# A change to a kernel

A Trainium2 kernel in raw Bass. Each change is traced through the code before it is run; then its result is given, and at the end why.

## The inputs

From the reference program:

~~~python
kernel_name = 'mk_flamingo_gated_d1_seqx_r4_1c551d'
~~~

The reference program's inputs, by name, type and shape:

~~~text
x: float32 [32, 128, 256]
ctx_768: float32 [32, 128, 192]
g_xattn: float32 [1]
g_ffn: float32 [1]
L0_xattn_Wq: float32 [256, 1024]
L0_xattn_Wk: float32 [192, 1024]
L0_xattn_Wv: float32 [192, 1024]
L0_xattn_Wo: float32 [1024, 256]
L0_xattn_bo: float32 [256]
L0_ffn_gate_w: float32 [8, 256]
L0_ffn_fc1_w: float32 [8, 1024, 256]
L0_ffn_fc1_b: float32 [8, 1, 1024]
L0_ffn_fc2_w: float32 [8, 1024, 256]
L0_ffn_fc2_b: float32 [8, 1, 256]
~~~

## The kernel

This version passes the check below. Parts that the changes do not touch are left out, as marked.

~~~python
import concourse.bass as bass
from concourse import mybir
from contextlib import ExitStack
P = 128
B, S, D, DE = 32, 128, 256, 192
HEADS, DH = 16, 64
INNER = HEADS * DH
E, H = 8, 1024
N = B * S
CAP = 2 * ((N + E - 1) // E)
EPS = 1e-5
SCALE = 1.0 / 8.0
GB = 4
NG = B // GB
TOK = GB * S
NP = HEADS // 2
DK = D // P
# ... lines 18 to 20 left out
EH = CAP // P
W = D + 2
# ... lines 23 to 25 left out
LINE_UP = 64 // 4
def pass_gate(eng, sem):
    eng.sem_inc(sem, 1)
class Route:
    def __init__(self, sb, tag, nb, u32):
        self.nb = nb
        self.logits, self.top, self.topi = sb(f"logits{tag}", [P, nb, E]), sb(f"top{tag}", [P, nb, E]), sb(f"topi{tag}", [P, nb, E], u32)
        self.choice, self.gdiff = sb(f"choice{tag}", [P, 2, nb]), sb(f"gdiff{tag}", [P, nb])
        self.mask, self.before = sb(f"mask{tag}", [P, 2, nb + 1, E]), sb(f"before{tag}", [P, 2, nb + 1, E])
        self.place, self.loc = sb(f"place{tag}", [P, 3, nb, E]), sb(f"loc{tag}", [P, 3, nb])
        self.late, self.slot = sb(f"late{tag}", [P, 2, nb]), sb(f"slot{tag}", [P, 2, nb])
        self.slots = sb(f"slots{tag}", [P, 2, nb], u32)
class Steps:
    def __init__(self, eng, sem):
        self.eng, self.sem, self.base, self.n = eng, sem, 0, 0
    def mark(self, ins):
        ins.then_inc(self.sem, 1)
        self.n += 1
        return self.n
    def after(self, n=None):
        self.eng.wait_ge(self.sem, self.base + (self.n if n is None else n))
    def enter(self, base):
        self.base, self.n = base, 0
# ... lines 49 to 55 stand in the diff
    g, j = divmod(u, NP)
    if g == 0:
        return ["GC"] if j == 5 else []
    return MISC.get(j, [])
def gated_block(nc, x, ctxT, g_x, g_f, wq, wk, wv, wo, bo, gateT, fc1T, fc1b, fc2, fc2b, out):
    f32 = mybir.dt.float32
    disp = nc.dram_tensor("disp", [E * CAP, W], f32, kind="Internal").ap()
    weights = nc.dram_tensor("weights", [2, 2, TOK, P], f32, kind="Internal").ap()
    x_v = x.rearrange("b p d -> p b d")
    out_v = out.rearrange("b p d -> p b d")
    out_rows = out.rearrange("b p d -> (b p) d")
    with ExitStack() as keep:
        def sem(name):
            return keep.enter_context(nc.semaphore(name))
        fixed = keep.enter_context(nc.sbuf_tensor("fixed", [P, W + 2], f32))
        blank, tanh_g = fixed[:, 0:W], fixed[:, W:W + 2]
        taken = keep.enter_context(nc.sbuf_tensor("taken", [P, 2, 2, E], f32))
        ident = keep.enter_context(nc.sbuf_tensor("ident", [P, P], f32))
        first = keep.enter_context(nc.sbuf_tensor("first", [P, E, EH], f32))
        keep.enter_context(nc.sbuf_tensor("round_up", [P, ROUND_UP], f32))
        w1_raw = keep.enter_context(nc.sbuf_tensor("w1_raw", [P, DK, H], f32))
        w2_raw = keep.enter_context(nc.sbuf_tensor("w2_raw", [P, HK, D], f32))
        w1_split = [keep.enter_context(nc.sbuf_tensor(f"w1_split{n}", [P, DK, H], mybir.dt.float32r)) for n in range(2)]
        w2_split = [keep.enter_context(nc.sbuf_tensor(f"w2_split{n}", [P, HK, D], mybir.dt.float32r)) for n in range(2)]
        s_e0_lo = sem("e0_lo")
        shared = (s_e0_lo, first, blank, taken, tanh_g, ident, w1_raw, w2_raw, w1_split, w2_split)
        block = keep.enter_context(nc.Block())
        with ExitStack() as ctx:
            attention(nc, ctx, block, sem, x_v, out_v, disp, weights, ctxT, g_x, g_f, wq, wk, wv, wo, bo, gateT, fc1T, fc2, shared)
        with ExitStack() as ctx:
            experts(nc, ctx, block, sem, out_rows, disp, fc1T, fc1b, fc2, fc2b, shared)
# ... lines 87 to 96 left out
def attention(nc, ctx, block, sem, x_v, out_v, disp, weights, ctxT, g_x, g_f, wq, wk, wv, wo, bo, gateT, fc1T, fc2, shared):
# ... lines 98 to 101 left out
    s_e0_lo, first, blank, taken, tanh_g, ident, w1_raw, w2_raw, w1_split, w2_split = shared
    (wq_h, wq_l), (wo_h, wo_l) = w1_split, w2_split
    blocks = [w1_raw[:, par, :].rearrange("p (h t) -> p h t", h=2) for par in range(2)]
# ... lines 105 to 109 left out
    xT_h, xT_l = sb("xT_h", [P, DK, TOK], f32r), sb("xT_l", [P, DK, TOK], f32r)
    c_h, c_l, c_d, c_t = ([sb(f"{n}{par}", [P, TOK], f32r) for par in range(2)] for n in ("c_h", "c_l", "c_d", "c_t"))
    c_raw = sb("c_raw", [P, 2, TOK])
# ... lines 113 to 115 left out
    rows = sb("rows", [P, 3, GB, D])
    xn, xr, x1 = (rows[:, n] for n in range(3))
    flat_rows = rows.rearrange("p a b d -> p a (b d)")
    q_sb, k_sb = sb("q_sb", [P, TOK]), [sb(f"k_sb{par}", [P, TOK]) for par in range(2)]
    pT = sb("pT", [P, 2, TOK])
    sb("line_up", [P, LINE_UP])
    aT_h, aT_l = sb("aT_h", [P, NP, TOK], f32r), sb("aT_l", [P, NP, TOK], f32r)
    packed = sb("packed", [P, GB, W])
    flat_packed = packed.rearrange("p b w -> p (b w)")
    packed_last = [c_raw.rearrange("p a t -> p (a t)")[:, 0:2 * W].rearrange("p (b w) -> p b w", b=2), packed[:, 0:2, :]]
    wv_raw, wk_raw = [work[:, 0:INNER], flat_rows[:, 1]], [flat_rows[:, 2], flat_packed[:, 0:INNER]]
    tri, ones, iota = (sb(n, [P, P]) for n in ("tri", "ones", "iota"))
    bias_o = sb("bias_o", [P, D])
# ... lines 129 to 144 left out
    def ps(name):
        return ctx.enter_context(nc.psum_tensor(name, [P, TOK], f32))
    key_bank, value_bank, query_bank, out_bank = ps("key_bank"), ps("value_bank"), ps("query_bank"), ps("out_bank")
    score = [ps("score0"), ps("score1")]
    probT = [ps("probT0"), ps("probT1")]
    (
        s_consts, s_wo_in, s_c_in, s_x_in, s_xr_in, s_small_in, s_w_hi,
        s_w_lo, s_tanh, s_bias_o, s_blank, s_q_ready, s_k_ready, s_v_ready, s_s_ready, s_pt_ready,
        s_av_ready, s_o_ready, s_xt_ready, s_lg_ready, s_pr_ready, s_packed, s_f_ready, s_at_hi,
        s_f_hi, s_q_done, s_k_done, s_v_done, s_pt_done0, s_pt_done1, s_at_split, s_f_split, s_negmax,
        s_exp, s_p_ready, s_o_done, s_xa_done, s_xb_done, s_lg_done, s_pr_done, s_first_done, s_stats1,
        s_rstd1, s_xn_ready, s_stats2, s_rstd2, s_xn2_ready, s_mask_ready, s_gdiff, s_gexp,
        s_slot_ready, s_blank_out, s_disp, s_disp_done, s_c_ready, s_xr_ready, s_x1_out, s_w_rest,
        s_dve_self, s_pool_self, s_dve_gate, s_pool_gate, s_e0_in, s_c0_hi, s_e0_hi, s_gc_ready, s_gc_done,
        s_shift, s_shift2, s_before, s_lt_ready, s_lt_done, s_second, s_minus_mean, s_pair_in, s_beat, s_probs_out,
    ) = (sem("a_" + name) for name in (
        "consts", "wo_in", "c_in", "x_in", "xr_in", "small_in", "w_hi",
        "w_lo", "tanh", "bias_o", "blank", "q_ready", "k_ready", "v_ready", "s_ready", "pt_ready",
        "av_ready", "o_ready", "xt_ready", "lg_ready", "pr_ready", "packed", "f_ready", "at_hi",
        "f_hi", "q_done", "k_done", "v_done", "pt_done0", "pt_done1", "at_split", "f_split", "negmax",
        "exp", "p_ready", "o_done", "xa_done", "xb_done", "lg_done", "pr_done", "first_done", "stats1",
        "rstd1", "xn_ready", "stats2", "rstd2", "xn2_ready", "mask_ready", "gdiff", "gexp",
        "slot_ready", "blank_out", "disp", "disp_done", "c_ready", "xr_ready", "x1_out", "w_rest",
        "dve_self", "pool_self", "dve_gate", "pool_gate", "e0_in", "c0_hi", "e0_hi", "gc_ready", "gc_done",
        "shift", "shift2", "before", "lt_ready", "lt_done", "second", "minus_mean", "pair_in", "beat", "probs_out",
    ))
    s_store = [sem(f"a_store{hh}") for hh in range(2)]
    s_blocks = [[sem(f"a_blocks{hh}{par}") for par in range(2)] for hh in range(2)]
    s_wv_in, s_wq_in, s_wk_in = ([sem(f"a_{n}_in{half}") for half in range(2)] for n in ("wv", "wq", "wk"))
    def misc_done(kind, g):
        return {
            "O0": (s_o_done, 2 * g - 1), "O1": (s_o_done, 2 * g), "XA": (s_xa_done, g), "XB": (s_xb_done, g),
            "LT": (s_lt_done, g), "LX": (s_lg_done, g), "PR": (s_pr_done, g), "GC": (s_gc_done, 1),
        }[kind]
    def query_bank_free(u):
        kinds = misc_of(u - 1) if u else []
        return misc_done(kinds[0], (u - 1) // NP) if kinds else (s_q_done, u)
    def last_bank(b):
        return (query_bank, value_bank, score[0], score[1])[b]
    def attended_bank(w):
        return key_bank if w == STEPS - 1 else out_bank
    @block.sync
    def _(sp):
        def load_x(g, dst, done_sem):
            sp.dma_start(rows[:, dst], x_v[:, bass.ds(g * GB, GB), :]).then_inc(done_sem, 16)
        def load_ctx(g):
            cols = bass.ds(g * TOK, TOK)
            sp.dma_start(c_raw[:, 0, :], ctxT[0:P, cols]).then_inc(s_c_in, 16)
            sp.dma_start(c_raw[0:R2, 1, :], ctxT[P:DE, cols]).then_inc(s_c_in, 16)
            sp.dma_start(c_raw[R2:P, 1, :], ctxT[P:DE, cols]).then_inc(s_c_in, 16)
        load_x(0, 0, s_x_in)
        load_ctx(0)
        def load_kv(w, dst, half, done_sem):
            cols = slice(half * HALF, (half + 1) * HALF)
# ... lines 199 to 201 left out
        for half in range(2):
            cols = slice(half * HALF, (half + 1) * HALF)
            load_kv(wv, wv_raw[half], half, s_wv_in[half])
            if half == 0:
                sp.dma_start(w1_raw[:, :, 0:P], wq[:, 0:P].rearrange("(k p) n -> p k n", p=P)).then_inc(s_pair_in, 16)
                sp.dma_start(wk_raw[0][:, 0:P], wk[0:P, 0:P]).then_inc(s_pair_in, 16)
                sp.dma_start(wk_raw[0][0:R2, HALF:HALF + P], wk[P:DE, 0:P]).then_inc(s_pair_in, 16)
                sp.dma_start(wk_raw[0][R2:P, HALF:HALF + P], wk[P:DE, 0:P]).then_inc(s_pair_in, 16)
                pair_cols = slice(P, HALF)
                sp.dma_start(w1_raw[:, :, pair_cols], wq[:, pair_cols].rearrange("(k p) n -> p k n", p=P)).then_inc(s_wq_in[0], 16)
                sp.dma_start(wk_raw[0][:, P:HALF], wk[0:P, pair_cols]).then_inc(s_wk_in[0], 16)
                sp.dma_start(wk_raw[0][0:R2, HALF + P:INNER], wk[P:DE, pair_cols]).then_inc(s_wk_in[0], 16)
                sp.dma_start(wk_raw[0][R2:P, HALF + P:INNER], wk[P:DE, pair_cols]).then_inc(s_wk_in[0], 16)
            else:
                sp.dma_start(w1_raw[:, :, cols], wq[:, cols].rearrange("(k p) n -> p k n", p=P)).then_inc(s_wq_in[1], 16)
                load_kv(wk, wk_raw[1], 1, s_wk_in[1])
        for k, (src, n) in enumerate(((g_x, 0), (g_f, 1))):
            sp.dma_start(tanh_g[:, n:n + 1], src.rearrange("(o n) -> o n", o=1).to_broadcast([P, 1])).then_inc(s_small_in, 16)
        sp.dma_start(bias_o[:, :], bo.rearrange("(o n) -> o n", o=1).to_broadcast([P, D])).then_inc(s_small_in, 16)
        sp.dma_start(gate_sb[:, :, :], gateT.rearrange("(k p) e -> p k e", p=P)).then_inc(s_small_in, 16)
        sp.dma_start(w2_raw[:, :, :], wo.rearrange("(j p) n -> p j n", p=P)).then_inc(s_wo_in, 16)
        def bounce(w):
            for hh in range(2):
                sp.wait_ge(s_p_ready, 2 * w + hh + 1)
                if w > 1:
                    sp.wait_ge((s_pt_done0, s_pt_done1)[hh], w - 1)
                sp.dma_start(weights[w % 2, hh].rearrange("(b p) k -> p b k", p=P),
                             probs[w % 2][:, hh * GB:(hh + 1) * GB, :]).then_inc(s_store[hh], 16)
            for hh in range(2):
                sp.wait_ge(s_store[hh], 16 * (w + 1))
                sp.sem_inc(s_probs_out, 1)
                for q in range(P // SQ):
                    sp.dma_start(blocks[w % 2][q * SQ:(q + 1) * SQ, hh, :].rearrange("s (t d) -> s t d", d=SQ),
                                 weights[w % 2, hh][:, q * SQ:(q + 1) * SQ].rearrange("(t s) d -> s t d", s=SQ)).then_inc(
                                     s_blocks[hh][w % 2], 16)
        def step(u):
            g, j = divmod(u, NP)
            if u == 1:
                sp.wait_ge(s_w_lo, 3)
# ... lines 241 to 269 stand in the diff
        sp.wait_ge(s_c_ready, 1)
        load_ctx(1)
        for u in range(STEPS):
            step(u)
        for done in (s_pt_done0, s_pt_done1):
            sp.wait_ge(done, BOUNCED)
        load_first_layer(sp, fc1T, 0, w1_raw, s_e0_in)
        store(NG - 1, NG + 1)
        sp.wait_ge(s_x1_out, 16 * NG)
        sp.wait_ge(s_disp_done, NG + 1)
        sp.wait_ge(s_x_in, 16 * NG)
        sp.wait_ge(s_c_in, 48 * NG)
    @block.gpsimd
    def _(pool):
        me = Steps(pool, s_pool_self)
        me.mark(nc.gpsimd.memset(ident[:, :], 0.0))
        me.mark(nc.gpsimd.memset(tri[:, :], 1.0))
        nc.gpsimd.memset(ones[:, :], 1.0)
        nc.gpsimd.memset(lower_half[:, :], 0.0)
        nc.gpsimd.memset(mhalf[:, :], -0.5)
        for r in (route, *halves):
            nc.gpsimd.memset(r.mask[:, :, :, :], 0.0)
            nc.gpsimd.memset(r.before[:, :, :, :], 0.0)
# ... lines 293 to 303 left out
        nc.gpsimd.memset(blank[:, 0:D], 0.0)
        nc.gpsimd.memset(blank[:, D:D + 1], float(N))
        nc.gpsimd.memset(blank[:, D + 1:W], 0.0).then_inc(s_blank, 1)
        me.mark(nc.gpsimd.iota(token[:, :], pattern=[[P, GB]], base=-TOK, channel_multiplier=1,
                               allow_small_or_imprecise_dtypes=True))
        me.after()
        pool.sem_inc(s_consts, 1)
        def copy(out_, in_):
            return nc.gpsimd.tensor_scalar(out_, in_, 1.0, 0.0, ALU.mult, ALU.add)
        def rstd(var_mv, var, r, ready, value, out_sem, b=slice(0, GB)):
# ... lines 314 to 333 left out
        def split(pieces):
# ... lines 335 to 343 left out
            pool.sem_inc(s_w_rest, 1)
        cols, whole = slice(HALF, INNER), slice(0, P)
        pool.wait_ge(s_w_lo, 4)
        pool.wait_ge(s_wv_in[1], 48)
        split([(wv_h[:, cols], wv_l[:, cols], wv_raw[1][:, 0:HALF], whole), (wv_d[:, cols], wv_e[:, cols], wv_raw[1][:, HALF:INNER], slice(R2, P))])
# ... lines 349 to 351 left out
        split([(wk_h[:, cols], wk_l[:, cols], wk_raw[1][:, 0:HALF], whole), (wk_d[:, cols], wk_e[:, cols], wk_raw[1][:, HALF:INNER], slice(0, R2))])
        pool.wait_ge(s_wo_in, 16)
        split([(wo_h[:, j, :], wo_l[:, j, :], w2_raw[:, j, :], whole) for j in range(NP)])
        def add_bias(g):
            pool.wait_ge(s_xr_in, 16 * g)
# ... lines 357 to 360 left out
        def next_tokens():
            pass_gate(pool, s_pool_gate)
            me.mark(nc.gpsimd.tensor_scalar(token[:, :], token[:, :], float(TOK), None, ALU.add))
            me.after()
            pass_gate(pool, s_pool_gate)
        def row_ready(n):
            pool.wait_ge(s_xn2_ready, n)
            pool.wait_ge(s_gexp, n)
            pool.wait_ge(s_slot_ready, n)
            pool.wait_ge(s_packed, n)
            pass_gate(pool, s_pool_gate)
        def scatter(slots, rows_, j, b, landed=s_disp):
            pool.indirect_dma_start(
                out=disp[:, :], out_offset=bass.IndirectOffsetOnAxis(ap=slots[:, j, b:b + 1], axis=0),
                in_=rows_[:, b, :], in_offset=None, bounds_check=E * CAP - 1, oob_is_err=False).then_inc(landed, 16)
        def prepare(g):
            pool.wait_ge(s_disp_done, g)
            next_tokens()
            copy(packed[:, :, D], token[:, :]).then_inc(s_packed, 1)
            row_ready(g)
        def scatter_alone(g, j):
            for b in range(GB):
                pool.wait_ge(s_disp, 16 * (2 * GB * (g - 1) + GB * j + b))
                scatter(route.slots, packed, j, b)
        def scatter_last_but_one(g):
            for j in range(2):
                pool.wait_ge(s_disp, 16 * (2 * GB * (g - 1) + GB * j))
                for b in range(GB):
# ... lines 389 to 395 stand in the diff
        def iteration(g, has_prev, has_next):
            if has_prev:
                add_bias(g)
            if g > 1:
                prepare(g - 1)
                scatter_alone(g - 1, 0)
            if g == 0:
                split_ctx(1)
            if has_next:
                rstd(mv1, var1, rstd1, s_stats1, g + 2, s_rstd1)
            if g > 1:
                scatter_alone(g - 1, 1)
                dispatched(g - 1)
            if has_prev:
                rstd(mv2, var2, rstd2, s_stats2, g, s_rstd2)
            if g == 1:
                dispatched(0)
            if g < NG - 2:
                pool.wait_ge(s_k_ready, NP * (g + 1))
                pool.wait_ge(s_v_ready, NP * (g + 1))
                split_ctx(g + 2)
            if g == NG - 1:
                add_bias(NG)
                prepare(g)
                scatter_last_but_one(g)
        def finish():
            next_tokens()
            copy(packed_last[0][:, :, D], token[:, 0:2]).then_inc(s_packed, 1)
            rstd(mv2, var2, rstd2, s_stats2, NG, s_rstd2, slice(0, 2))
            dispatched(NG - 1)
            copy(packed_last[1][:, :, D], token[:, 2:4]).then_inc(s_packed, 1)
            for h in range(2):
# ... lines 428 to 430 left out
                pool.sem_inc(s_beat, 1)
                if h == 0:
                    rstd(mv2, var2, rstd2, s_stats2, NG + 1, s_rstd2, slice(2, 4))
# ... lines 434 to 437 left out
                pool.sem_inc(s_beat, 1)
            pool.wait_ge(s_disp, 16 * (2 * GB * NG - 2))
            pool.sem_inc(s_disp_done, 1)
# ... lines 441 to 445 left out
    def _(pe):
        mm = nc.tensor.matmul
        pe.wait_ge(s_consts, 1)
        def query(u):
            c = slice((u % NP) * P, (u % NP + 1) * P)
            pe.wait_ge(*query_bank_free(u))
            if u % NP == 0:
                pe.wait_ge(s_f_split, 2 * (u // NP) + 2)
# ... lines 454 to 457 left out
            if u == NP // 2:
# ... lines 459 to 464 left out
        def keys_main(i):
            g, j = divmod(i, NP)
            c = slice(j * P, (j + 1) * P)
# ... lines 468 to 473 left out
            if i == NP // 2:
# ... lines 475 to 481 left out
        def keys_rest(i):
            g, j = divmod(i, NP)
            c = slice(j * P, (j + 1) * P)
            mm(key_bank[:, :], wk_e[0:R2, c], c_d[g % 2][0:R2, :], start=False, stop=True).then_inc(s_k_ready, 1)
        def values_main(bank, i):
            g, n = divmod(i, NP)
            b, half = n % GB, n // GB
            cols, keys = slice(half * HALF, (half + 1) * HALF), slice(b * P, (b + 1) * P)
# ... lines 490 to 497 left out
        def values_rest(bank, i):
            g, n = divmod(i, NP)
            b, half = n % GB, n // GB
            cols, keys = slice(half * HALF, (half + 1) * HALF), slice(b * P, (b + 1) * P)
# ... lines 502 to 506 left out
        def transpose_probs(w):
            for hh in range(2):
                pe.wait_ge(s_p_ready, 2 * w + hh + 1)
                pe.wait_ge((s_pt_done0, s_pt_done1)[hh], w)
# ... lines 511 to 513 left out
        def weigh_values(w):
            g, j = divmod(w, NP)
            bank = attended_bank(w)
            pe.wait_ge(s_v_done, NP * g + GB * (j // GB + 1))
            pe.wait_ge(s_pt_done0, w + 1)
            pe.wait_ge(s_pt_done1, w + 1)
            for b in range(GB):
                for hh in range(2):
                    cols = slice((j % 4) * P + hh * DH, (j % 4) * P + (hh + 1) * DH)
                    last = mm(bank[hh * DH:(hh + 1) * DH, b * P:(b + 1) * P], v_sb[:, j // 4, b, cols],
                              pT[:, hh, b * P:(b + 1) * P], start=True, stop=True)
            last.then_inc(s_av_ready, 1)
        def scores(u):
# ... lines 527 to 529 left out
            for b in range(GB):
                for hh in range(2):
                    r, t = slice(hh * DH, (hh + 1) * DH), slice(b * P, (b + 1) * P)
# ... lines 533 to 535 left out
        def project_out(bank, g, b0):
# ... lines 537 to 540 left out
            for i in range(2):
                o, t = bank[:, i * D:(i + 1) * D], slice((b0 + i) * P, (b0 + i + 1) * P)
                for j in range(NP):
                    if i == 0 and j == NP - 1:
# ... lines 545 to 547 left out
                    last = mm(o, aT_l[:, j, t], wo_h[:, j, :], start=False, stop=(j == NP - 1))
# ... lines 549 to 555 left out
        def misc(kind, bank, g):
            if kind in ("O0", "O1"):
                project_out(bank, g, 0 if kind == "O0" else 2)
            elif kind in ("XA", "XB"):
                pe.wait_ge(s_o_done, 2 * g)
# ... lines 561 to 588 left out
        def project_pairs(pairs, batches):
            for j in pairs:
                pe.wait_ge(s_at_split, STEPS - NP + j + 1)
                for b in batches:
                    o, t = last_bank(b)[:, 0:D], slice(b * P, (b + 1) * P)
                    mm(o, aT_h[:, j, t], wo_h[:, j, :], start=(j == 0), stop=False)
                    mm(o, aT_h[:, j, t], wo_l[:, j, :], start=False, stop=False)
                    last = mm(o, aT_l[:, j, t], wo_h[:, j, :], start=False, stop=(j == NP - 1))
                    if j == NP - 1 and b % 2 == 1:
                        last.then_inc(s_o_ready, 1)
        def step(u):
# ... lines 600 to 613 left out
            if kinds:
                pe.wait_ge(s_q_done, u + 1)
                misc(kinds[0], query_bank, u // NP)
            if kinds[1:]:
                pe.wait_ge(s_at_split, w)
                misc(kinds[1], out_bank, u // NP)
            if u % NP == NP - 1 and u + 1 < STEPS:
                pe.wait_ge(s_xn_ready, u // NP + 2)
# ... lines 622 to 631 left out
            if w >= 0:
                if kinds[1:]:
                    pe.wait_ge(*misc_done(kinds[1], u // NP))
# ... lines 635 to 637 left out
        def wait_warm(bank, count):
            keep_warm(nc, bank, wk_h[:, 0:P], wk_h[:, 0:TOK], count)
        def finish():
            def transpose_x1(half):
                pe.wait_ge(s_o_done, 2 * NG - 1 + half)
                pe.wait_ge((s_pt_done0, s_pt_done1)[half], 8 * NG)
# ... lines 644 to 699 left out
    def _(act):
# ... lines 701 to 712 left out
        high(wk_h[:, 0:P], wk_raw[0][:, 0:P])
        high(wk_d[:, 0:P], wk_raw[0][:, HALF:HALF + P]).then_inc(s_w_hi, 1)
        for k in range(DK):
            act.wait_ge(s_f_ready, k + 1)
            high(xT_h[:, k, :], (query_bank, out_bank)[k][:, :]).then_inc(s_f_hi, 1)
        act.wait_ge(s_wq_in[0], 16)
        high(wq_h[:, :, P:HALF], w1_raw[:, :, P:HALF]).then_inc(s_w_hi, 1)
        act.wait_ge(s_wk_in[0], 48)
        high(wk_h[:, P:HALF], wk_raw[0][:, P:HALF])
        high(wk_d[:, P:HALF], wk_raw[0][:, HALF + P:INNER]).then_inc(s_w_hi, 1)
        act.wait_ge(s_v_ready, 1)
        high(v_sb[:, 0, 0, :], value_bank[:, :]).then_inc(s_v_done, 1)
        def normalise_x1(batches, dst, ready, n):
            act.wait_ge(ready, n)
            for i, b in enumerate(batches):
                last = nc.scalar.activation(dst[:, i, 0:D], x1[:, b, :], ACT.Identity, bias=shift2[:, b:b + 1], scale=rstd2[:, b:b + 1])
            return last
        def gates():
            act.wait_ge(s_small_in, 64)
            nc.scalar.activation(tanh_g[:, :], tanh_g[:, :], ACT.Tanh).then_inc(s_tanh, 1)
        def attention_high(w):
            act.wait_ge(s_av_ready, w + 1)
            high(aT_h[:, w % NP, :], attended_bank(w)[:, :]).then_inc(s_at_hi, 1)
        def exponentials(w, hh):
            act.wait_ge(s_negmax, 2 * w + 1 + hh)
            if 1 < w < BOUNCED + 2:
                act.wait_ge(s_probs_out, 2 * (w - 2) + hh + 1)
            elif w > 1:
                act.wait_ge(s_pt_ready, 2 * (w - 2 - BOUNCED) + hh + 1)
            for b in range(GB):
                c = hh * GB + b
                last = nc.scalar.activation(probs[w % 2][:, c, :], score[hh][:, b * P:(b + 1) * P], ACT.Exp,
                                            bias=negmax[:, w % 2, c:c + 1], accum_out=sums[:, w % 2, c:c + 1])
            last.then_inc(s_exp, 1)
        def keys_out(i):
            act.wait_ge(s_k_ready, i + 1)
            high(k_sb[i % 2][:, :], key_bank[:, :]).then_inc(s_k_done, 1)
        def values_out(i):
            g, n = divmod(i, NP)
            act.wait_ge(s_v_ready, i + 1)
            if g > 0 and n % GB == 0:
                act.wait_ge(s_av_ready, NP * (g - 1) + GB * (n // GB + 1))
            high(v_sb[:, n // GB, n % GB, :], value_bank[:, :]).then_inc(s_v_done, 1)
        def step(u):
            g, kinds = u // NP, misc_of(u)
            if u > 0:
                exponentials(u - 1, 0)
            if u > 3:
                attention_high(u - 4)
            if u > 0:
                exponentials(u - 1, 1)
            act.wait_ge(s_q_ready, u + 1)
            high(q_sb[:, :], query_bank[:, :], SCALE).then_inc(s_q_done, 1)
            if "XA" in kinds:
                act.wait_ge(s_xt_ready, 2 * g - 1)
                high(xn2T[:, 0, :], query_bank[:, :]).then_inc(s_xa_done, 1)
            if "LT" in kinds:
                act.wait_ge(s_lt_ready, g)
                high(logitsT[:, :], query_bank[:, 0:P]).then_inc(s_lt_done, 1)
            if "PR" in kinds:
                act.wait_ge(s_gdiff, g)
                act.wait_ge(s_disp_done, g)
                nc.scalar.activation(packed[:, :, D + 1], route.gdiff[:, :], ACT.Exp).then_inc(s_gexp, 1)
            if g > 1 and u % NP == 0:
                normalise_x1((2, 3), packed[:, 2:4], s_shift2, g - 1).then_inc(s_xn2_ready, 1)
            if u % NP == NP - 1 and g < NG - 1:
                for k in range(DK):
                    act.wait_ge(s_f_ready, 2 * g + 3 + k)
                    high(xT_h[:, k, :], probT[k][:, :]).then_inc(s_f_hi, 1)
            if u == 0:
                keys_out(0)
            if u + 1 < STEPS:
                keys_out(u + 1)
            if u + V_AHEAD < STEPS:
                values_out(u + V_AHEAD)
            if "PR" in kinds:
                normalise_x1((0, 1), packed[:, 0:2], s_shift2, g)
            if u == 1:
                gates()
        def finish():
            attention_high(STEPS - 4)
            exponentials(STEPS - 1, 0)
            attention_high(STEPS - 3)
            exponentials(STEPS - 1, 1)
            normalise_x1((2, 3), packed[:, 2:4], s_shift2, NG - 1).then_inc(s_xn2_ready, 1)
            attention_high(STEPS - 2)
            attention_high(STEPS - 1)
            act.wait_ge(s_e0_in, 32)
            for k in range(DK):
                high(wq_h[:, k, :], w1_raw[:, k, :]).then_inc(s_e0_hi, 1)
            for half in range(2):
                act.wait_ge(s_xt_ready, 2 * (NG - 1) + 1 + half)
                high(xn2T[:, :, half * 2 * P:(half + 1) * 2 * P],
                     probT[half][:, :].rearrange("p (k t) -> p k t", k=DK)).then_inc(s_xa_done, 1)
                if half == 1:
                    act.wait_ge(s_o_ready, 2 * NG)
                    high(wo_h[:, :, :], w2_raw[:, :, :]).then_inc(s_e0_hi, 1)
                normalise_x1((2 * half, 2 * half + 1), packed_last[half], s_shift2, NG + half).then_inc(s_xn2_ready, 1)
                act.wait_ge(s_gdiff, NG + half)
                nc.scalar.activation(packed_last[half][:, :, D + 1], halves[half].gdiff[:, :], ACT.Exp).then_inc(s_gexp, 1)
        for u in range(STEPS):
            step(u)
        finish()
    @block.vector
    def _(dve):
        me = Steps(dve, s_dve_self)
        V = nc.vector
# ... lines 820 to 867 left out
        def route_masks(r, n):
# ... lines 869 to 879 left out
            V.tensor_tensor(r.mask[:, :, 0:r.nb, :], iota[:, 0:E].unsqueeze(1).unsqueeze(1).to_broadcast([P, 2, r.nb, E]),
                            r.choice[:, :, :].unsqueeze(3).to_broadcast([P, 2, r.nb, E]), ALU.is_equal).then_inc(s_mask_ready, 1)
            V.tensor_scalar(r.slot[:, 0, :], r.choice[:, 0, :], float(CAP), None, ALU.mult)
            V.tensor_scalar(r.slot[:, 1, :], r.choice[:, 1, :], float(CAP), float(CAP - 1), ALU.mult, ALU.add)
        def route_before(r, n):
# ... lines 885 to 893 left out
            dve.sem_inc(s_before, 1)
# ... lines 895 to 899 left out
        def route_counts(r, n, bank):
            dve.wait_ge(s_pr_ready, n)
            pr = bank[:, 0:2 * (r.nb + 1) * E].rearrange("p (j b e) -> p j b e", j=2, b=r.nb + 1)
            V.tensor_tensor(r.place[:, 0:2], pr[:, :, 0:r.nb, :], taken[:, (n + 1) % 2].unsqueeze(2).to_broadcast([P, 2, r.nb, E]),
                            ALU.add)
            V.tensor_tensor(taken[:, n % 2], pr[:, :, r.nb, :], taken[:, (n + 1) % 2], ALU.add).then_inc(s_pr_done, 1)
        def route_slots(r, n, landed):
            dve.wait_ge(s_pr_done, n)
            i = me.mark(V.tensor_tensor(r.place[:, 0:2], r.place[:, 0:2], r.mask[:, :, 0:r.nb, :], ALU.mult))
            i = me.mark(V.tensor_tensor(r.place[:, 2], r.mask[:, 1, 0:r.nb, :],
                                        taken[:, n % 2, 0, :].unsqueeze(1).to_broadcast([P, r.nb, E]), ALU.mult))
            me.after(i)
            i = me.mark(V.tensor_reduce(r.loc[:, :, :], r.place[:, :, :, :], axis=AX, op=ALU.add))
            me.after(i)
            i = me.mark(V.tensor_tensor(r.loc[:, 2, :], r.loc[:, 2, :], r.loc[:, 1, :], ALU.add))
            i = me.mark(V.tensor_tensor(r.slot[:, 0, :], r.slot[:, 0, :], r.loc[:, 0, :], ALU.add))
            i = me.mark(V.tensor_tensor(r.slot[:, 1, :], r.slot[:, 1, :], r.loc[:, 1, :], ALU.subtract))
            me.after(i)
            i = me.mark(V.tensor_scalar(r.late[:, :, :], r.loc[:, 0:3:2, :], float(CAP), BIG, ALU.is_ge, ALU.mult))
            me.after(i)
            if landed:
                dve.wait_ge(s_disp_done, landed)
            V.tensor_tensor(r.slots[:, :, :], r.slot[:, :, :], r.late[:, :, :], ALU.add).then_inc(s_slot_ready, 1)
        def attention_low(w):
            dve.wait_ge(s_at_hi, w + 1)
            low(aT_l[:, w % NP, :], attended_bank(w)[:, :], aT_h[:, w % NP, :]).then_inc(s_at_split, 1)
        def maxima(w):
            for hh in range(2):
                dve.wait_ge(s_s_ready, 2 * w + 1 + hh)
                V.tensor_reduce(negmax[:, w % 2, hh * GB:(hh + 1) * GB],
                                score[hh][:, :].rearrange("p (i k) -> p i k", i=GB), axis=AX, op=ALU.max,
                                negate=True).then_inc(s_negmax, 1)
        def probs_out(w):
# ... lines 933 to 944 stand in the diff
            n = me.mark(V.reciprocal(rsum[:, c], sums[:, w % 2, c]))
            me.after(n)
            V.tensor_tensor(probs[w % 2][:, c, :], probs[w % 2][:, c, :],
                            rsum[:, c].unsqueeze(2).to_broadcast([P, GB, P]), ALU.mult).then_inc(s_p_ready, 1)
        def residual_start(g):
            dve.wait_ge(s_xr_ready, g)
            if g > 1:
                dve.wait_ge(s_x1_out, 16 * g - 16)
                dve.wait_ge(s_xn2_ready, g - 1)
        def residual(g, bank, n):
            dve.wait_ge(s_o_ready, 2 * g - 1 + n)
            V.scalar_tensor_tensor(out=x1[:, 2 * n:2 * n + 2, :], in0=bank[:, :].rearrange("p (b d) -> p b d", b=2),
                                   scalar=tanh_g[:, 0:1], in1=xr[:, 2 * n:2 * n + 2, :], op0=ALU.mult,
                                   op1=ALU.add).then_inc(s_o_done, 1)
        def step(u):
            g, j = divmod(u, NP)
# ... lines 961 to 966 stand in the diff
                route_before(route, g)
                gate_logits(route, g, slice(0, GB))
            if u > 0:
                scale_probs(u - 1, 0)
# ... lines 971 to 983 stand in the diff
                dve.wait_ge(s_o_done, 2 * g)
                whole_stats(row_stats(x1, stats2, (2, 3)), stats2, mv2, s_stats2)
            if g > 1 and j == 0:
                route_slots(route, g - 1, g - 1)
            if u > 0:
                scale_probs(u - 1, 1)
            if u == 4:
                dve.wait_ge(s_tanh, 1)
                V.tensor_scalar(bias_o[:, :], bias_o[:, :], tanh_g[:, 0:1], None, ALU.mult).then_inc(s_bias_o, 1)
            if has_next and j == NP - 1:
                for k in range(DK):
                    dve.wait_ge(s_f_hi, 2 * g + 3 + k)
                    low(xT_l[:, k, :], probT[k][:, :], xT_h[:, k, :]).then_inc(s_f_split, 1)
            if has_prev and j == 3:
                residual_start(g)
                residual(g, query_bank, 0)
                dve.wait_ge(s_o_done, 2 * g - 1)
                row_stats(x1, stats2, (0, 1))
                residual(g, out_bank, 1)
            if has_prev and j == 4:
                dve.wait_ge(s_xt_ready, 2 * g)
                V.tensor_copy(xn2T[:, 1, :], out_bank[:, :]).then_inc(s_xb_done, 1)
            if has_prev and j == 6:
                route_logits(route, g, query_bank[:, 0:P].rearrange("p (b c) -> p b c", b=GB)[:, :, 0:E])
            if g == 0 and j == 5:
                dve.wait_ge(s_gc_ready, 1)
                for k in range(DK):
                    last = V.scalar_tensor_tensor(out=gate_sb[:, k, :], in0=query_bank[:, 0:E], scalar=-1.0 / D, in1=gate_sb[:, k, :],
# ... lines 1012 to 1015 left out
        def finish():
# ... lines 1017 to 1028 left out
            def residual_half(half):
                dve.wait_ge(s_o_ready, 2 * NG - 1 + half)
                for b in (2 * half, 2 * half + 1):
                    last = V.scalar_tensor_tensor(out=x1[:, b, :], in0=last_bank(b)[:, 0:D], scalar=tanh_g[:, 0:1], in1=xr[:, b, :],
                                                  op0=ALU.mult, op1=ALU.add)
                last.then_inc(s_o_done, 1)
            def stats_half(half):
                both = (2 * half, 2 * half + 1)
                dve.wait_ge(s_o_done, 2 * NG - 1 + half)
                whole_stats(row_stats(x1, stats2, both), stats2, mv2, s_stats2, both)
            def choose_half(half):
                both = slice(2 * half, 2 * half + 2)
# ... lines 1041 to 1061 left out
            V.tensor_tensor(first[:, :, :], rank[:, :, :],
                            taken[:, (NG + 1) % 2, 0, :].unsqueeze(2).to_broadcast([P, E, EH]), ALU.is_lt).then_inc(s_first_done, 1)
# ... lines 1064 to 1072 left out
def experts(nc, ctx, block, sem, out_rows, disp, fc1T, fc1b, fc2, fc2b, shared):
# ... lines 1074 to 1077 left out
    s_e0_lo, first, blank, taken, tanh_g, ident, w1_raw, w2_raw, w1_split, w2_split = shared
    w1_h, w1_l = [w1_split[0], sb("w1_h1", [P, DK, H], f32r)], [w1_split[1], sb("w1_l1", [P, DK, H], f32r)]
    w2_h, w2_l = [w2_split[0], sb("w2_h1", [P, HK, D], f32r)], [w2_split[1], sb("w2_l1", [P, HK, D], f32r)]
    eo = [sb(f"eo_{n}", [P, GB, D]) for n in range(2)]
    rT_h, rT_l = sb("rT_h", [P, DK, TOK], f32r), sb("rT_l", [P, DK, TOK], f32r)
    hid = [sb(f"hid{n}", [P, TOK]) for n in range(2)]
    sb("line_up_hid", [P, LINE_UP])
    hid_h, hid_l = sb("hid_h", [P, HK, TOK], f32r), sb("hid_l", [P, HK, TOK], f32r)
    shares_b2 = sb("shares_b2", [P, GB, D])
    first_rows = sb("first_rows", [P, GB, W])
    blocks = [sb(f"blocks_{n}", [P, DK, TOK]) for n in range(2)]
    turned = sb("turned", [P, DK, TOK])
    tags = [sb(f"tags_{n}", [P, GB, W - D]) for n in range(2)]
    b2 = [sb(f"b2_{n}", [P, D]) for n in range(2)]
# ... lines 1092 to 1095 left out
    def ps(name):
        return ctx.enter_context(nc.psum_tensor(name, [P, TOK], f32))
# ... lines 1098 to 1104 left out
    ) = (sem("e_" + name) for name in (
# ... lines 1106 to 1112 left out
    disp_v = disp.rearrange("(e s) w -> e s w", e=E)
# ... lines 1114 to 1122 left out
    def _(sp):
        def load_bias(e, par):
            sp.dma_start(b1[par][:, :], fc1b[bass.ds(e, 1), :, :].rearrange("o p m -> p (o m)")).then_inc(biases[par], 16)
            sp.dma_start(b2[par][:, :], fc2b[bass.ds(e, 1), 0, :].to_broadcast([P, D])).then_inc(biases[par], 16)
        def step(e, nxt, par, first=False):
# ... lines 1128 to 1137 left out
            load_bias(nxt, 1 - par)
# ... lines 1139 to 1144 left out
        def load_rows(e, half):
            src = disp_v[bass.ds(e, 1), half * TOK:(half + 1) * TOK, :]
            for k in range(DK):
                for q in range(P // SQ):
                    d = slice(k * P + q * SQ, k * P + (q + 1) * SQ)
                    sp.dma_start(blocks[half][q * SQ:(q + 1) * SQ, k, :].rearrange("s (t d) -> s t d", d=SQ),
                                 src[:, :, d].rearrange("o (t s) d -> s (o t) d", s=SQ)).then_inc(rows_in[half], 16)
            sp.dma_start(tags[half][:, :, :], src[:, :, D:W].rearrange("o (i p) w -> p (o i) w", p=P)).then_inc(rows_in[half], 16)
        sp.dma_start(first_rows[:, :, :], disp[0:TOK, :].rearrange("(i p) w -> p i w", p=P)).then_inc(s_first_rows, 16)
# ... lines 1154 to 1169 left out
    def _(pool):
        def scatter(n, e, par, half):
# ... lines 1172 to 1183 left out
        def step(e, par):
            for half in range(2):
                scatter(2 * e + half, e, par, half)
# ... lines 1187 to 1194 left out
    def _(pe):
# ... lines 1196 to 1202 left out
        def first_up():
            c = [slice(m * P, (m + 1) * P) for m in range(2)]
# ... lines 1205 to 1215 left out
        def group(n, e, par, half):
            if n == 0:
                first_up()
            for m in range(2 if n == 0 else 0, HK):
# ... lines 1220 to 1229 left out
                c = slice(m * P, (m + 1) * P)
                o = up_bank(n, m)[:, :]
                for k in range(DK):
                    mm(o, w1_h[par][:, k, c], rT_h[:, k, :], start=(k == 0), stop=False)
                    mm(o, w1_h[par][:, k, c], rT_l[:, k, :], start=False, stop=False)
                    last = mm(o, w1_l[par][:, k, c], rT_h[:, k, :], start=False, stop=(k == DK - 1))
                last.then_inc(s_up_ready, 1)
            for k, i in [(k, i) for tiles in (((0, 1), (2,), (3,)) if n < LAST else ((0,), (1,), (2,), (3,))) for k in range(HK) for i in tiles]:
# ... lines 1238 to 1241 left out
                t = slice(i * P, (i + 1) * P)
                o = down[i][:, 0:D]
                if k == 0 and i == 0:
                    mm(down[0][:, 0:P // 2], hid_h[:, 0, t], w2_h[par][:, 0, 0:P // 2], start=True, stop=True)
                mm(o, hid_h[:, k, t], w2_h[par][:, k, :], start=(k == 0), stop=False)
                mm(o, hid_h[:, k, t], w2_l[par][:, k, :], start=False, stop=False)
                last = mm(o, hid_l[:, k, t], w2_h[par][:, k, :], start=False, stop=(k == HK - 1))
                if k == HK - 1:
                    last.then_inc(s_down_ready, 1)
        def wait_warm(count):
            keep_warm(nc, down[0], w1_h[0][:, 0, 0:P], w1_h[0][:, 0, 0:TOK], count)
# ... lines 1253 to 1260 left out
    def _(act):
        def split_high(e, par):
            act.wait_ge(s_w_in, 16 * e)
            nc.scalar.activation(w1_h[par][:, :, :], w1_raw[:, :, :], ACT.Copy).then_inc(s_w_hi, 1)
            act.wait_ge(s_w2_in, 16 * e)
            nc.scalar.activation(w2_h[par][:, :, :], w2_raw[:, :, :], ACT.Copy).then_inc(s_w_hi, 1)
# ... lines 1267 to 1275 left out
        def group(n, e, par, half):
            if half == 0:
                act.wait_ge(biases[par], 16 * (e - par) + 32)
            for m in range(HK):
# ... lines 1280 to 1282 left out
                nc.scalar.activation(hid[m % 2][:, :], up_bank(n, m)[:, :], ACT.Relu, bias=b1[par][:, m:m + 1]).then_inc(s_hid, 1)
            if n < LAST:
                high_rows(n + 1)
            if half == 0 and e < E - 1:
                split_high(e + 1, 1 - par)
# ... lines 1288 to 1290 left out
            for i in range(GB):
                last = nc.scalar.activation(shares_b2[:, i, :], b2[par][:, :], ACT.Copy, scale=gate[half][:, i:i + 1])
# ... lines 1293 to 1300 left out
    def _(dve):
        me = Steps(dve, s_dve_self)
        V = nc.vector
        def meta(n, e, half):
# ... lines 1305 to 1308 left out
            tag = first_rows[:, :, D:W] if n == 0 else tags[half][:, :, :]
# ... lines 1310 to 1320 left out
        def turn_rows(n):
            dve.wait_ge(rows_in[n % 2], loads_of(n))
            for k in range(DK):
                V.transpose(turned[:, k, :], blocks[n % 2][:, k, :]).then_inc(s_turned, 1)
# ... lines 1325 to 1329 left out
        def split_first_layer(e, par):
            dve.wait_ge(s_w_hi, 2 * e - 1)
            V.tensor_tensor(w1_l[par][:, :, :], w1_raw[:, :, :], w1_h[par][:, :, :].bitcast(f32), ALU.subtract).then_inc(s_w1_lo, 1)
        def split_second_layer(e, par):
            dve.wait_ge(s_w_hi, 2 * e)
            V.tensor_tensor(w2_l[par][:, :, :], w2_raw[:, :, :], w2_h[par][:, :, :].bitcast(f32),
                            ALU.subtract).then_inc(s_w_lo, 1)
        def group(n, e, par, half):
            if half == 0:
                dve.wait_ge(biases[par], 16 * (e - par) + 32)
# ... lines 1340 to 1349 left out
            if e < E - 1:
                (split_first_layer, split_second_layer)[half](e + 1, 1 - par)
            dve.wait_ge(s_shares_b2, n + 1)
            for i in range(GB):
                dve.wait_ge(s_down_ready, 4 * n + i + 1)
                V.scalar_tensor_tensor(out=eo[half][:, i, :], in0=down[i][:, 0:D], scalar=gate[half][:, i:i + 1],
# ... lines 1356 to 1362 left out
def kernel(**inputs):
# ... lines 1364 to 1384 left out
    out = nc.dram_tensor("out_dram", (B, S, D), _mybir.dt.float32, kind="ExternalOutput").ap()
# ... lines 1386 to 1388 left out
~~~

## The check

Each version is built for the chip and then run in the instruction-level simulator with its race detector on. The run must end, and the outputs must be finite and agree with the reference within bounds. A version can fail by a data race, a semaphore race, a deadlock, NaN or inf, wrong values, a read of memory that it has not written, or a refusal by the build. The simulator fills memory that was never written with NaN and refuses most reads of bytes that still belong to an earlier tile. The race detector takes semaphore waits and drains, with what follows from them, as order. Queue order serves between TensorE's matmuls and transposes, except in the row-tile case below; on another engine it does not order a compute instruction's write after an earlier compute instruction's read, whatever the distance. It also counts as data races, when nothing orders them, two engines on one PSUM bank and 32-partition quadrant, reads included; two matmuls from different row tiles of one tiling mode into one bank and quadrant; and two Pool instructions in which different Q7 cores both read or both write the same 16 partitions, the cores being counted from each operand's start partition. A wait on an engine's compute instruction covers its earlier compute instructions. Most reads of SBUF or PSUM bytes last written under another tensor's name are refused, padding included.

## Change 1, to the kernel above

~~~diff
--- before.py
+++ after.py
@@ -49,7 +49,6 @@
 STEPS = NG * NP
 MISC = {3: ["O0", "O1"], 4: ["XA", "XB"], 5: ["LT"], 6: ["LX"], 7: ["PR"]}
 BOUNCED = STEPS - 3
-BLANKS = 8
 QUAD = 32
 SQ = 32
 def misc_of(u):
@@ -241,29 +240,27 @@
                 sp.wait_ge(s_w_rest, 2)
             if 0 < u <= BOUNCED:
                 bounce(u - 1)
-            if g > 0 and j == 0:
-                if g > 1:
-                    sp.wait_ge(s_o_done, 2 * g - 2)
-                load_x(g - 1, 1, s_xr_in)
             if g < NG - 1 and j == 0:
                 sp.wait_ge(s_f_ready, 2 * g + 2)
                 load_x(g + 1, 0, s_x_in)
-            if g < NG - 2 and j == (4, 1)[min(g, 1)]:
+            if j == 4:
+                if g > 0:
+                    sp.wait_ge(s_o_done, 2 * g)
+                load_x(g, 1, s_xr_in)
+            if g < NG - 2 and j == (5, 3)[min(g, 1)]:
                 sp.wait_ge(s_c_ready, g + 2)
                 load_ctx(g + 2)
-            if 1 <= u <= BLANKS:
+            if u == 0:
                 sp.wait_ge(s_blank, 1)
-                rows_of = slice((u - 1) * E * CAP // BLANKS, u * E * CAP // BLANKS)
-                sp.dma_start(disp[rows_of, :].rearrange("(t p) w -> p t w", p=P),
-                             blank[:, :].unsqueeze(1).to_broadcast([P, E * CAP // BLANKS // P, W])).then_inc(s_blank_out, 16)
-            if u == BLANKS + 2:
+                sp.dma_start(disp[0:TOK, :].rearrange("(t p) w -> p t w", p=P),
+                             blank[:, :].unsqueeze(1).to_broadcast([P, TOK // P, W])).then_inc(s_blank_out, 16)
+                sp.dma_start(disp[TOK:E * CAP, D:W].rearrange("(t p) w -> p t w", p=P),
+                             blank[:, D:W].unsqueeze(1).to_broadcast([P, (E * CAP - TOK) // P, W - D])).then_inc(s_blank_out, 16)
+            if u == NP + 3:
                 sp.wait_ge(s_w_rest, 4)
                 load_second_layer(sp, fc2, 0, w2_raw, s_e0_in)
             if g > 0 and j == 5:
                 store(g - 1, g)
-            if g == NG - 1 and j == 5:
-                sp.wait_ge(s_o_done, 2 * NG - 2)
-                load_x(NG - 1, 1, s_xr_in)
         def store(g, whole):
             sp.wait_ge(s_stats2, whole)
             sp.dma_start(out_v[:, bass.ds(g * GB, GB), :], x1).then_inc(s_x1_out, 16)
@@ -389,7 +386,7 @@
                     scatter(route.slots, packed, j, b)
         def dispatched(g):
             if isinstance(g, int) and g == 0:
-                pool.wait_ge(s_blank_out, 16 * BLANKS)
+                pool.wait_ge(s_blank_out, 32)
             else:
                 pool.wait_ge(s_disp, 16 * 2 * GB * g)
             pool.sem_inc(s_disp_done, 1)
@@ -933,12 +930,11 @@
             for hh, pt_done in enumerate((s_pt_done0, s_pt_done1)):
                 dve.wait_ge(s_pt_ready, 2 * (w - BOUNCED) + 1 + hh)
                 V.tensor_copy(pT[:, hh, :], probT[hh][:, :]).then_inc(pt_done, 1)
-        def turn_probs(w):
-            if w > 0:
+        def turn_probs(w, hh):
+            if w > 0 and hh == 0:
                 dve.wait_ge(s_av_ready, w)
-            for hh, pt_done in enumerate((s_pt_done0, s_pt_done1)):
-                dve.wait_ge(s_blocks[hh][w % 2], 16 * (P // SQ) * (w // 2 + 1))
-                V.transpose(pT[:, hh, :], blocks[w % 2][:, hh, :]).then_inc(pt_done, 1)
+            dve.wait_ge(s_blocks[hh][w % 2], 16 * (P // SQ) * (w // 2 + 1))
+            V.transpose(pT[:, hh, :], blocks[w % 2][:, hh, :]).then_inc((s_pt_done0, s_pt_done1)[hh], 1)
         def scale_probs(w, hh):
             c = slice(hh * GB, (hh + 1) * GB)
             dve.wait_ge(s_exp, 2 * w + 1 + hh)
@@ -961,6 +957,8 @@
             has_prev, has_next = g > 0, g < NG - 1
             if u > 0:
                 maxima(u - 1)
+            if u > 2:
+                turn_probs(u - 3, 0)
             if has_prev and j == 7:
                 route_masks(route, g)
             if has_prev and j == 7:
@@ -971,13 +969,13 @@
             if u > 3:
                 attention_low(u - 4)
             if u > 2:
-                turn_probs(u - 3)
-            if has_next and j == (2, 3, 1)[min(g, 2)]:
+                turn_probs(u - 3, 1)
+            if has_next and j == (2, 3, 2)[min(g, 2)]:
                 dve.wait_ge(s_x_in, 16 * g + 32)
                 row_stats(xn, stats1, (0, 1))
-            if has_next and j == (3, 4, 2)[min(g, 2)]:
+            if has_next and j == (3, 4, 3)[min(g, 2)]:
                 whole_stats(row_stats(xn, stats1, (2, 3)), stats1, mv1, s_stats1)
-            if has_next and j == (5, 5, 4)[min(g, 2)]:
+            if has_next and j == 5:
                 dve.wait_ge(s_rstd1, g + 2)
                 normalise(xn, xn, mv1, rstd1, s_xn_ready)
             if has_prev and j == 4:
~~~

### Trace

1. The hunks, in order.
- Constant `BLANKS` is removed.
- SP `step`: the `xr` load (`rows[:, 1]`, `s_xr_in`) moves from (g, j=0), loading group g-1, to (g, j=4), loading group g after `s_o_done >= 2g`; the extra load at (NG-1, j=5) goes. `load_ctx(g+2)` moves to j=5 for g=0 and j=3 otherwise. The blanking of `disp` becomes two DMAs at u=0: full rows 0:TOK, and columns D:W of the remaining rows. `load_second_layer` moves from u=10 to u=11.
- Pool `dispatched(0)`: `s_blank_out` threshold goes from 128 to 32.
- DVE `turn_probs` is split per `hh` (`pT`, `blocks`, `s_blocks`, `s_pt_done0/1`).
- DVE `step`: `turn_probs(u-3, 0)` moves up behind `maxima`.
- DVE `step`: the `xn` statistics and `normalise` move later for g >= 2.

Constants: N=4096, CAP=1024, E*CAP=8192, TOK=512, NG=8, NP=8, STEPS=64, BOUNCED=61, W=258.

2. The new `xr` load at u=4. Does `rows[:, 1]` still hold something live? `wv_raw = [work[:, 0:INNER], flat_rows[:, 1]]`, so `wv_raw[1]` is the `xr` bytes (4×256 = 1024 floats). They are written by `load_kv(wv, wv_raw[1], 1, s_wv_in[1])` and read by Pool's first `split` after `pool.wait_ge(s_wv_in[1], 48)`. For g=0 the new load has no wait of its own. Earlier on SP, the `u == 1` branch ends in `sp.wait_ge(s_w_rest, 2)`, by indentation in the hunk context. `split` ends with `pool.sem_inc(s_w_rest, 1)`, and the `wv` split is the first one printed after the definition, so value 2 includes it. Whether `split` waits for its own reads before that increment is in lines 335 to 343, left out. On the printed lines SP passes `s_w_rest >= 2` at u=1, before u=4.

3. The `xr` counts. Old: loads of groups 0..6 at u=8,16,…,56, then group 7 at u=61. New: groups 0..7 at u=4,12,…,60. Eight loads both ways, the n-th bringing `s_xr_in` to 16n, which `add_bias(g)` waits on as `16 * g`. Can two loads be in flight on `s_xr_in`? Load g waits `s_o_done >= 2g`. That is `residual(g, out_bank, 1)` at DVE (g, j=3), which follows `residual_start(g)` on `s_xr_ready >= g`, which follows `add_bias(g)` and the landing of load g-1. The same wait covers the last reader of the previous `xr`. For g=7, `s_o_done >= 14` is the wait the removed block used at u=61. It now stands one step earlier.

4. Does that wait close a cycle on SP? At u=8g+4 SP has already issued `bounce(u-1)`. DVE step 8g+3 needs `turn_probs(8g, ·)`, fed by `bounce(8g)` at SP step 8g+1, and PE's O0/O1 at (g, 3). Everything SP supplies to these comes from steps before 8g+4. `residual_start` also needs `s_x1_out >= 16g-16`, from `store` at (g-1, 5), which is earlier too.

5. `load_ctx` keeps `sp.wait_ge(s_c_ready, g + 2)` and only moves later: group 2 at u=5, group g+2 at 8g+3. Pool's `split_ctx(g+2)` runs after `s_k_ready >= NP*(g+1)`, and its result is needed in group g+2. The load precedes that by more than a group. The six loads plus the first two still give `48 * NG`. `load_second_layer` keeps `s_w_rest >= 4` and overwrites `w2_raw` one step later; `s_e0_in >= 32` is awaited only in ACT's `finish`.

6. `turn_probs(w, 0)` early. It waits `s_av_ready >= w` with w=u-3, meaning `weigh_values(w-1)`, the last reader of `pT`, has finished. That matmul group needs `s_pt_done0/1 >= w`, given in DVE step u-1. In the old order `attention_low(u-4)` waited `s_at_hi >= u-3`, which implies the same `s_av_ready` value, but after `scale_probs(u-1, 0)`. ACT orders `exponentials(u-1, 0)` before `attention_high(u-4)` and it needs only `maxima(u-1)`. The place of `weigh_values` in PE's `step` is in left-out lines. For hh=1 the `pT[:, 1]` write has no wait of its own, but the hh=0 call earlier on the same sequencer has already passed `s_av_ready >= w`. At u=63, w=60 < BOUNCED, and `s_blocks[hh][0] >= 16*4*31` matches the 31 even bounces 0..60.

7. The statistics moves. For g >= 2: `row_stats` at j=2 and j=3, `normalise` at j=5, with their waits kept. Pool raises `s_rstd1` for g+2 in `iteration(g)` before `rstd(mv2, …)`; DVE gives `s_stats1` at j=3 and `s_stats2` at j=4, the same order, as g=1 nearly had it. PE awaits `s_xn_ready` at j=7.

8. The blanking counts. Two DMAs give 32, and `dispatched(0)` waits for 32, so only the full total meets it. The second DMA moves runs of 2 floats: 7680 rows, 60 per partition. The Trainium skill, DMA: Bandwidth & Descriptors, limits an SP DMA to 65,535 descriptors per engine; 7680 over 16 engines is 480. The source broadcast is the form the old code used, and `s_blank` still guards `blank`.

9. Which `disp` bytes are written before `experts` reads them? Before: all 8192×258. After: rows 0:512 in full, and columns 256:258 of rows 512:8192. Columns 0:256 of rows 512:8192 are written only by `scatter`, at the slots from `route_slots`: first choices at `choice*CAP + loc0`, second choices at `choice*CAP + CAP-1 - loc1`, with `late` slots pushed by `BIG` past `bounds_check`. There are 4096×2 = 8192 choices for 8192 slots. Every slot fills only if each expert draws at least 1024 choices, which with that total means exactly 1024 each. Routing by gate logits on drawn inputs does not give that; some experts fall short, and gaps stay in the middle of their range, which straddles both halves.

10. Who reads the gaps? `load_rows(e, half)` takes `disp_v[e, half*TOK:(half+1)*TOK, :]` and loads `src[:, :, d]` for every row into `blocks[half]`, with no condition on the tag. Only n=0 uses `first_rows` from `disp[0:TOK]`, the part still blanked. Eight experts with unequal counts summing to 8192 leave a short expert, very likely one other than expert 0, so a DMA reads `disp` bytes never written. Those bytes hold NaN. They pass through `V.transpose(turned…)`, the `rT_h`/`rT_l` split, the up matmuls as token columns, and the down matmuls as rows of `eo`. The contraction never mixes tokens, so the NaN stays in gap rows. Their tag is `float(N)`, one past the last row of `out_rows`, so by design they would be dropped at the output scatter, whose lines are left out.

11. Weighing. The moved loads, the split transposes and the counts close on printed waits; the riskiest, the u=4 load over `wv_raw[1]`, rests on `sp.wait_ge(s_w_rest, 2)`. The fault certain on every schedule is the read of unwritten `disp` columns in `load_rows`. Two labels compete: NaN on the way, or a read of never-written memory. The stated refusals concern bytes of an earlier tile or another tensor's name; `disp` is fresh DRAM under one name, so the read should return the NaN fill. A pass remains possible if only outputs are checked for finiteness, since the rows carry an out-of-range tag. The forecast is NaN entering `blocks` and the expert computation.

Verdict before the run: it produces NaN or inf (chance of passing: 35 in 100).

### Result

The version produced NaN or inf.

~~~text
NonfiniteError: disp has 320 nan elements, 1.953125%
~~~

## Trying a fix

Steps 9 and 10 found it. In `disp`, 320 elements at 1.953125% make 16384 in all, one `load_rows` block of 32 by 16 by 32; the 320 fit ten unwritten rows of 32 columns. The second blanking must cover columns 0:W, since every reader takes whole rows.

~~~diff
--- before.py
+++ after.py
@@ -255,6 +255,6 @@
                 sp.dma_start(disp[0:TOK, :].rearrange("(t p) w -> p t w", p=P),
                              blank[:, :].unsqueeze(1).to_broadcast([P, TOK // P, W])).then_inc(s_blank_out, 16)
-                sp.dma_start(disp[TOK:E * CAP, D:W].rearrange("(t p) w -> p t w", p=P),
-                             blank[:, D:W].unsqueeze(1).to_broadcast([P, (E * CAP - TOK) // P, W - D])).then_inc(s_blank_out, 16)
+                sp.dma_start(disp[TOK:E * CAP, :].rearrange("(t p) w -> p t w", p=P),
+                             blank[:, :].unsqueeze(1).to_broadcast([P, (E * CAP - TOK) // P, W])).then_inc(s_blank_out, 16)
             if u == NP + 3:
                 sp.wait_ge(s_w_rest, 4)
~~~

Both DMAs together now write all 8192 rows and 258 columns before `dispatched(0)` passes 32, so every gap row holds zeros and the tag `float(N)`. The regions stay disjoint, the semaphore total stays 32 and the row runs number 480 per engine. No space is added. What remains is a race or wrong value hidden by the NaN, for example in the moved `xr` loads; the printed waits speak against it. Chance of passing: 88 in 100.

The patched version passed the check.

The pass confirms that blanking 0:W of rows 512 to 8191 removes the failure, and it named no second fault; the patched version was not run on a chip. The patch cures the fault and gives up the narrow second blanking. A third DMA over columns 0:D of rows 512 to 8191, beside the narrow one and with the threshold at 48, would write the same bytes; it was not run. "every reader takes whole rows" is false: a `load_rows` DMA takes 32 columns or D:W, which together cover the row.

## Why change 1 failed

The rule that decides the case comes from the message: NaN in `disp` fails the run at a read, before outputs are compared. Before the change, the eight `BLANKS` DMAs over full rows protected the same `load_rows`, and `dispatched(0)` waited for all of them.

Harm on a chip is unsettled (not run): the printed matmuls keep tokens apart, but the output scatter is left out.

The trace in hindsight. Steps 9 and 10 decided it. The result settles both doubts of step 11: the unwritten bytes were reported as NaN rather than refused, and the check is not limited to outputs. It fired on `disp` itself, so the path of step 10 through `turned`, `rT_h` and `eo` played no part. Step 9's "straddles both halves" was a guess that the message does not test: one such DMA covers one half. Step 2 (`split` before `s_w_rest`), step 6 (PE's `step`) and step 10 (the output scatter) rested on left-out lines. Step 6 is wrong that `exponentials(u-1, 0)` "needs only `maxima(u-1)`": for most steps it also waits on `s_probs_out`, which SP raises in `bounce(u-3)`. That `bounce` comes at an earlier SP step, so no cycle follows from it. Step 5 is wrong that the result of `split_ctx(g+2)` is first needed in group g+2: `keys_out(u + 1)` takes the first keys of that group at ACT step 8g+15, the last of group g+1.

To carry over. When a change narrows the blanking of a buffer filled by a data-dependent scatter, compare the rows and columns still written unconditionally with those that later loads read unconditionally. Slots the scatter may leave empty must be covered across every column that is loaded, not only the tag columns.
